# Gated long-convolution layer with normalisations and a quantised gated feed-forward network

A Trainium2 kernel in raw Bass, and a series of changes to it. Each change is traced through the code, then its result is given.

The function `plan` gives one list of steps per sequence and two more to finish the last ones, and every compute engine walks the same list, doing its own part of each step. A list interleaves the four channel blocks of sequence i with the output, normalisation and feed-forward work of the sequences before it; a block carries the running number n = CB * i + c. The tensor engine writes eight PSUM banks: four `down` banks, `gate_ps`, `up_ps` and the two shared banks `bank[0]` and `bank[1]`. For several operands that go through the tensor engine again, the scalar engine copies a bank to a high part and the vector engine subtracts that from the bank to get the low part. Counting semaphores such as `pt_lo_done` and `vt_lo_done`, awaited at counts built from n, order the reuse of banks and buffers, together with the order of each engine's queue.

## The inputs

The reference program's inputs, by name, type and shape:

~~~text
L0_attn_x: float32 [8, 512, 512]
L0_attn_in_proj_w: float32 [1536, 512]
L0_attn_in_proj_b: float32 [1536]
L0_attn_short_w: float32 [1536, 1, 3]
L0_attn_short_b: float32 [1536]
L0_attn_mlp_w0: float32 [64, 3]
L0_attn_mlp_b0: float32 [64]
L0_attn_sin_freq: float32 [1, 64]
L0_attn_mlp_w1: float32 [64, 64]
L0_attn_mlp_b1: float32 [64]
L0_attn_mlp_w2: float32 [64, 64]
L0_attn_mlp_b2: float32 [64]
L0_attn_mlp_w3: float32 [512, 64]
L0_attn_filter_bias: float32 [512]
L0_attn_out_proj_w: float32 [512, 512]
L0_attn_out_proj_b: float32 [512]
L0_ffn_wq_gate: int32 [1408, 512]
L0_ffn_s_gate: float32 [1408]
L0_ffn_wq_up: int32 [1408, 512]
L0_ffn_s_up: float32 [1408]
L0_ffn_wq_down: int32 [512, 1408]
L0_ffn_s_down: float32 [512]
~~~

## The kernel

This version passes the check below. Parts that the changes do not touch are left out, as marked.

~~~python
from contextlib import ExitStack
import concourse.bass as bass
from concourse import mybir
P = 128
NSEQ, L, D = 8, 512, 512
HID = 1408
TB = L // P
CB = D // P
HB = HID // P
TAPS = 3
ORDER = 64
EPS = 1e-5
ZERO_POINT = 128.0
V, X1, X0 = 0, 1, 2
COLS = {V: 2, X1: 1, X0: 0}
MAGIC = 12582912.0
TWO_PI = 6.283185307179586
TWO_PI_HI = 6.28125
PI_BELOW = 3.1415925
F32 = mybir.dt.float32
F32R = mybir.dt.float32r
F16 = mybir.dt.float16
BF16 = mybir.dt.bfloat16
I32 = mybir.dt.int32
ALU = mybir.AluOpType
ACT = mybir.ActivationFunctionType
def plan(i, attn, prev, ffn, tail):
    steps = [("ip", 0, V), ("conv", 0, V), ("ip", 0, X1)] * attn
    steps += [("dn", -2, HB - 1)] * tail
    steps += [("conv", 0, X1), ("v1", 0)] * attn
    steps += [("ip", 0, X0)] * attn + [("tp", -1, 0), ("ptsplit", -1, 0)] * prev + [("conv", 0, X0)] * attn
    steps += [("tv", 0), ("vsplit", 0)] * attn
    steps += [("iv", -1, 0), ("tp", -1, 1), ("ptsplit", -1, 1), ("iv", -1, 1), ("z", -1), ("resid", -1)] * prev
    steps += [("fw", 0)] * attn
    steps += [("ln2", -2, 0), ("ln2", -2, 1), ("norm2", -2, 0), ("norm2", -2, 1)] * tail
    steps += [("prod", 0, 0), ("prod", 0, 1), ("prod", 0, 2)] * attn
    steps += [("op", -1, tb) for tb in range(TB)] * prev
    ln1 = [("ln1", -1, 0), ("ln1", -1, 1)] * prev
    norm1 = [("norm1", -1, 0), ("norm1", -1, 1)] * prev
    x2t = [step for tb in range(TB) for step in (("x2t", -1, tb), ("x2split", -1, tb))] * ffn
    if not attn:
        steps += ln1 + norm1 + x2t
        for j in range(HB if ffn else 0):
            steps += [("gu", -1, j)] + [("dn", -1, j - 1)] * (j > 0) + [("h", -1, j)]
        return steps
    steps += ln1 + [("ip", 1, V), ("conv", 1, V), ("ip", 1, X1), ("conv", 1, X1), ("v1", 1)] + norm1
    steps += [("ip", 1, X0), ("tp", 0, 0), ("ptsplit", 0, 0), ("conv", 1, X0), ("tv", 1), ("vsplit", 1), ("iv", 0, 0)]
    steps += [("tp", 0, 1), ("ptsplit", 0, 1), ("iv", 0, 1), ("z", 0), ("fw", 1)]
    steps += [("prod", 1, 0)] + x2t + [("prod", 1, 1)]
    steps += [("gu", -1, 0)] * ffn + [("prod", 1, 2)]
    steps += [("h", -1, 0), ("gu", -1, 1), ("dn", -1, 0), ("h", -1, 1)] * ffn
    def gate_up(j):
        return [("gu", -1, j)] * ffn
    def hidden(j):
        return [("h", -1, j)] * ffn
    def downs(j):
        return [("dn", -1, j)] * ffn
    for c, (a, b, k, e, f) in ((2, (2, 3, 4, None, 5)), (3, (6, 7, 8, 9, 10))):
        steps += [("ip", c, V), ("conv", c, V)] + downs(a - 1) + gate_up(a)
        steps += [("ip", c, X1)] + hidden(a) + [("conv", c, X1), ("v1", c), ("tp", c - 1, 0), ("ptsplit", c - 1, 0)]
        steps += downs(a) + [("ip", c, X0), ("conv", c, X0)] + gate_up(b) + [("iv", c - 1, 0)] + hidden(b)
        steps += [("tp", c - 1, 1), ("ptsplit", c - 1, 1)] + downs(b) + gate_up(k) + [("iv", c - 1, 1)]
        steps += hidden(k) + [("z", c - 1)]
        if c == CB - 1 and i != NSEQ - 1:
            steps += [("xt", 0, 0), ("xsplit", 0, 0), ("xt", 0, 1), ("xsplit", 0, 1)]
            steps += downs(k) + [("xt", 0, 2), ("xsplit", 0, 2), ("xt", 0, 3), ("xsplit", 0, 3)]
        elif c == CB - 1:
            steps += downs(k)
        if c == CB - 1:
            steps += gate_up(e) + [("tv", c), ("vsplit", c)] + hidden(e) + downs(e)
        else:
            steps += [("tv", c), ("vsplit", c)] + downs(k)
        steps += [("fw", c), ("prod", c, 0)] + gate_up(f) + [("prod", c, 1)] + hidden(f) + [("prod", c, 2)]
    return steps
PRODUCTS = [
    [(2, 2, 0), (2, 1, 1)],
    [(0, 2, 0), (0, 2, 1)],
    [(0, 2, 2), (0, 1, 3)],
]
FIRST_TO_TARGET = {(2, 2, 0), (0, 2, 0)}
STEPS_BEFORE = [[0, 2], [5, 7], [10, 13]]
SUMS_BEFORE = [[None, 0], [None, 1], [2, 3]]
PROD_STEPS, IM_SUMS = 16, 4
BANK_B_READ, BANK_A_READ = 4, 15
def build(nc, x, win, wout, wg, wu, wd, fwd, shifted, inv, decay, z_pos, w0, w1, w2, w3, net_cols, fbias,
          conv_w, conv_cols, gate_cols, up_cols, down_row, out_row, identity, out):
    ctx = ExitStack()
    with ctx:
        def sb(name, shape, dt):
            return ctx.enter_context(nc.sbuf_tensor(name, shape, dt))
        def sem(name):
            return ctx.enter_context(nc.semaphore(name))
# ... lines 93 to 123 left out
        residual = [x_tile[:, 0, :], x_tile[:, 1, :], hid[:, :], res_extra[:, :]]
        hid_hi, hid_lo = (sb(f"hid_{n}", [P, L], F32R) for n in ("hi", "lo"))
        stats = sb("stats", [P, 2, TB, 6], F32)
        mean_gap, mean_twice, square_sum, var_eps = (
            sb(n, [P, 2, TB], F32) for n in ("mean_gap", "mean_twice", "square_sum", "var_eps"))
        rstd = sb("rstd", [P, 2, TB], F32)
        shift = sb("shift", [P, 2, TB], F32)
        down = [ctx.enter_context(nc.psum_tensor(f"down{n}", [P, D], F32)) for n in range(TB)]
        gate_ps = ctx.enter_context(nc.psum_tensor("gate_ps", [P, L], F32))
        up_ps = ctx.enter_context(nc.psum_tensor("up_ps", [P, L], F32))
        bank = [ctx.enter_context(nc.psum_tensor(f"attn{n}", [P, 512], F32)) for n in range(2)]
        proj_bank = [{V: bank[0], X1: gate_ps, X0: up_ps}] * 2 + [{V: bank[0], X1: bank[1], X0: bank[1]}] * 2
        v1t_bank = [gate_ps, gate_ps, bank[0], bank[0]]
        x2t_bank = [gate_ps, up_ps, gate_ps, up_ps]
        consts_in, taps_in, late_in = sem("consts_in"), sem("taps_in"), sem("late_in")
        decay_in = sem("decay_in")
        staged = [sem(f"staged{n}") for n in range(TB)]
        x_in = [sem(f"x_in{n}") for n in range(2)]
        res_in = [sem(f"res_in{n}") for n in range(TB)]
        stored = [sem(f"stored{n}") for n in range(TB)]
        stage_hi, stage_used, int_used = sem("stage_hi"), sem("stage_used"), sem("int_used")
        bias_step, half_set = sem("bias_step"), sem("half_set")
        net_mm, net_step, net_sin = sem("net_mm"), sem("net_step"), sem("net_sin")
        k_mm, k_done, filt_mm, filt_done = sem("k_mm"), sem("k_done"), sem("filt_mm"), sem("filt_done")
        xt_ready, ip_ready, tv_ready, fw_ready = sem("xt_ready"), sem("ip_ready"), sem("tv_ready"), sem("fw_ready")
# ... lines 149 to 162 left out
        def f32(ap):
            return ap.bitcast(F32)
# ... lines 165 to 181 left out
        NFLOAT, NCODE = len(floats), len(codes)
        def bodies(eng, run):
            run(0, plan(0, 1, 0, 0, 0))
            run(1, plan(1, 1, 1, 1, 0))
            with eng.Fori(2, NSEQ - 1) as i:
                run(i, plan(2, 1, 1, 1, 1))
            run(NSEQ - 1, plan(NSEQ - 1, 1, 1, 1, 1))
            run(NSEQ, plan(NSEQ, 0, 1, 1, 1))
            run(NSEQ + 1, plan(NSEQ + 1, 0, 0, 0, 1))
        block = ctx.enter_context(nc.Block())
        @block.sync
        def _(sp):
            def load_x(s, tb):
                n = s * TB + tb
                return sp.dma_start(x_tile[:, tb % 2, :], x[bass.ds(n * P, P), :] if not isinstance(n, int)
                                    else x[n * P:(n + 1) * P, :]).then_inc(x_in[tb % 2], 16)
            sp.dma_start(small_w[:, 1, :], w1).then_inc(consts_in, 16)
            sp.dma_start(small_w[:, 2, :], w2).then_inc(consts_in, 16)
            load_x(0, 0)
            load_x(0, 1)
            for n, (src, cols, *_) in enumerate(floats):
                if n >= TB:
                    sp.wait_ge(stage_used, n - TB + 1)
                sp.dma_start(x2[:, n % TB, :cols], src).then_inc(staged[n % TB], 16)
                if n == 4 or n == 5:
                    sp.wait_ge(xt_ready, n - 3)
                    load_x(0, n - 2)
            sp.wait_ge(filt_done, 2 * CB)
            sp.dma_start(down_scale[:, :], down_row).then_inc(late_in, 16)
            sp.dma_start(out_bias[:, :], out_row).then_inc(late_in, 16)
            for m, (src, cols, _) in enumerate(codes):
                n = NFLOAT + m
                if n - TB < NFLOAT:
                    sp.wait_ge(stage_used, n - TB + 1)
                else:
                    sp.wait_ge(int_used, n - TB - NFLOAT + 1)
                sp.dma_start(x2[:, n % TB, :cols].bitcast(I32), src).then_inc(staged[n % TB], 16)
            def run(i, steps):
                has = {(s[0], s[1]) for s in steps}
                if ("resid", -1) in steps:
                    load_residuals(i)
                if ("ln2", -2, 0) in steps:
                    store_outputs(i)
                if ("xt", 0) in has:
                    for tb in range(TB):
                        sp.wait_ge(xt_ready, TB * i + TB + tb - 1)
                        if ("resid", -1) in steps and tb < 2:
                            sp.wait_ge(ln_sum[0], TB * (i - 1) + tb + 1)
                        load_x(i + 1, tb)
            def load_residuals(i):
                s = i - 1
                for tb in range(TB):
                    if tb < 2:
                        if tb == 0:
                            sp.wait_ge(xt_ready, TB * NSEQ if isinstance(i, int) and i == NSEQ else TB * (i + 1))
                            if isinstance(i, int) and i == NSEQ:
                                sp.wait_ge(ln_sum[0], TB * s)
                    elif not (isinstance(i, int) and i == 1):
                        if tb == 2:
                            sp.wait_ge(h_lo_done, HB * s)
                        else:
                            sp.wait_ge(ln_sum[0], TB * s)
                    row = (s * TB + tb) * P
                    src = x[row:row + P, :] if isinstance(row, int) else x[bass.ds(row, P), :]
                    sp.dma_start(residual[tb], src).then_inc(res_in[tb], 16)
            def store_outputs(i):
                s = i - 2
                for tb in range(TB):
                    sp.wait_ge(ln_done[1], TB * s + tb + 1)
                    row = (s * TB + tb) * P
                    dst = out[row:row + P, :] if isinstance(row, int) else out[bass.ds(row, P), :]
                    sp.dma_start(dst, x2[:, tb, :]).then_inc(stored[tb], 16)
            bodies(sp, run)
            for tb in range(TB):
                sp.wait_ge(stored[tb], 16 * NSEQ)
        @block.scalar
        def _(act):
            A = nc.scalar.activation
# ... lines 260 to 274 left out
            def split_stage(n):
                src, cols, hi, _ = floats[n]
                act.wait_ge(staged[n % TB], 16 * (n // TB) + 16)
                A(hi, x2[:, n % TB, :cols], ACT.Copy).then_inc(stage_hi, 1)
            def xsplit(s, tb):
                act.wait_ge(xt_ready, TB * s + tb + 1)
                src = bank[tb % 2][:, :].rearrange("p (c t) -> p c t", c=CB)
                A(xT_hi[:, :, tb * P:(tb + 1) * P], src, ACT.Copy).then_inc(xt_hi_done, 1)
            for n in range(2):
                split_stage(n)
# ... lines 285 to 296 left out
            for m in range(2 * CB):
                act.wait_ge(filt_mm, m + 1)
                c, pair = m // 2, m % 2
                A(filt[:, c, 2 * pair:2 * pair + 2, :, :].rearrange("p d r f -> p (d r f)"), bank[m % 2][:, :],
                  ACT.Copy).then_inc(filt_done, 1)
            def conv(n, c, t):
                q = COLS[t] * CB + c
                dst = cv[t] if t != X0 else cx0[c % 2]
# ... lines 305 to 312 left out
                for a, b in ((0, 1), (1, 2), (2, L)):
                    last = A(dst[:, a:b], proj_bank[c][t][:, a:b], ACT.Identity, scale=taps[:, q, 2:3],
                             bias=conv_bias[:, min(a, 2), q:q + 1])
                last.then_inc(tap2_done, 1)
            def run(i, steps):
                for kind, *at in steps:
                    if kind in ("conv", "vsplit", "ptsplit", "z"):
                        c = at[0]
                        n = CB * i + c
                    if kind == "conv":
                        conv(n, c, at[1])
                    elif kind == "vsplit":
                        act.wait_ge(tv_ready, n + 1)
                        if not isinstance(n, int) or n > 0:
                            act.wait_ge(fw_ready, 2 * n)
                        A(vT_hi[:, :, :].rearrange("p a b -> p (a b)"), v1t_bank[c][:, :], ACT.Copy).then_inc(vt_hi_done, 1)
                    elif kind == "ptsplit":
                        h = at[1]
                        act.wait_ge(tp_ready, 2 * n + h + 1)
                        if not isinstance(n, int) or 2 * n + h > 0:
                            act.wait_ge(iv_ready, 2 * n + h)
                        A(pT_hi[:, :, :].rearrange("p a b -> p (a b)"), bank[0][:, :], ACT.Copy).then_inc(pt_hi_done, 1)
                    elif kind == "z":
                        cc = c % CB
                        act.wait_ge(z_done, n + 1)
                        if not isinstance(n, int) or n >= CB:
                            act.wait_ge(op_ready, n - cc)
                        A(z_hi[:, cc, :], cx0[cc % 2][:, :], ACT.Copy).then_inc(z_hi_done, 1)
                    elif kind == "xsplit":
                        tb = at[1]
# ... lines 343 to 350 left out
                    elif kind == "x2split":
                        s, tb = i + at[0], at[1]
                        act.wait_ge(x2t_ready, TB * s + tb + 1)
                        src = x2t_bank[tb][:, :].rearrange("p (c t) -> p c t", c=CB)
                        A(x2T_hi[:, :, tb * P:(tb + 1) * P], src, ACT.Copy).then_inc(x2t_hi_done, 1)
                    elif kind == "h":
                        s, j = i + at[0], at[1]
# ... lines 358 to 361 left out
                        if j == 0:
                            act.wait_ge(ln_sum[0], TB * s + 3)
                        A(hid[:, :], gate_ps[:, :], ACT.Silu, scale=gate_scale[:, j:j + 1]).then_inc(silu_done, 1)
                        act.wait_ge(h_done, m + 1)
                        if not isinstance(m, int) or m > 0:
                            act.wait_ge(dn_done, m)
                        A(hid_hi[:, :], hid[:, :], ACT.Copy).then_inc(h_hi_done, 1)
            bodies(act, run)
        @block.gpsimd
        def _(pool):
            G = nc.gpsimd
            G.memset(minus_half[:, :], -0.5).then_inc(half_set, 1)
            def convert(m0, count):
                for m in range(m0, min(m0 + count, NCODE)):
                    n, (_, cols, dst) = NFLOAT + m, codes[m]
                    pool.wait_ge(staged[n % TB], 16 * (n // TB) + 16)
                    G.tensor_scalar(dst, x2[:, n % TB, :cols].bitcast(I32), -ZERO_POINT, 1.0, ALU.add, ALU.mult)\
                     .then_inc(int_used, 1)
                return count
            def run(i, steps):
                converted = 0
                for kind, *at in steps:
# ... lines 384 to 388 left out
                    if kind == "v1":
                        pool.wait_ge(conv_done, 3 * n + 2)
                        G.tensor_tensor(cv[V][:, :], cv[V][:, :], cv[X1][:, :], ALU.mult).then_inc(v1_done, 1)
                    elif kind == "prod":
                        part = at[1]
# ... lines 394 to 433 left out
        def _(dve):
            Vv = nc.vector
            TT, STT, TS = Vv.tensor_tensor, Vv.scalar_tensor_tensor, Vv.tensor_scalar
            def split_stage(n):
                _, cols, hi, lo = floats[n]
                dve.wait_ge(stage_hi, n + 1)
                TT(lo, x2[:, n % TB, :cols], f32(hi), ALU.subtract).then_inc(stage_used, 1)
            def xsplit(s, tb):
                dve.wait_ge(xt_hi_done, TB * s + tb + 1)
                src = bank[tb % 2][:, :].rearrange("p (c t) -> p c t", c=CB)
                ts = slice(tb * P, (tb + 1) * P)
                TT(xT_lo[:, :, ts], src, f32(xT_hi[:, :, ts]), ALU.subtract).then_inc(xt_lo_done, 1)
# ... lines 446 to 480 left out
            for d in range(TB):
# ... lines 482 to 484 left out
                src = (by_re if d < 2 else by_im)[:, 4 * (d % 2):4 * (d % 2) + 4, :]
                TT(src, bank[d % 2][:, :].rearrange("p (a b) -> p a b", a=4), src, ALU.mult).then_inc(k_done, 1)
            dve.wait_ge(k_done, 1)
            TT(by_re[:1, :4, :], by_re[:1, :4, :], tmp[1][:1, :, :], ALU.add).then_inc(k_done, 1)
            for n in range(12, NFLOAT):
                split_stage(n)
            def products(n, c, part, seq, has_tail):
                if part == 0:
                    dve.wait_ge(fw_ready, 2 * n + 2)
                    if isinstance(n, int) and n == 0:
                        dve.wait_ge(filt_done, 2 * CB)
                    else:
                        dve.wait_ge(tp_ready, 2 * n)
                        dve.wait_ge(spec_done, n)
                if part == 0 and c == 0 and has_tail:
                    dve.wait_ge(ln_sum[1], TB * (seq - 1))
                for k, (j, blocks, d) in enumerate(PRODUCTS[part]):
                    u = bank[1 - j // 2][:, :2 * P * blocks].rearrange("p (a f) -> p a f", f=P)
                    rows = slice(2 * (j + d), 2 * (j + d) + 2 * blocks)
                    base = PROD_STEPS * n + STEPS_BEFORE[part][k]
                    re_k, im_k = (filt[:, c, d, r:r + 1, :].to_broadcast([P, 2 * blocks, P]) for r in range(2))
                    if (j, blocks, d) in FIRST_TO_TARGET:
                        TT(by_re[:, rows, :], u, re_k, ALU.mult).then_inc(prod_step, 1)
                        TT(by_im[:, rows, :], u, im_k, ALU.mult).then_inc(prod_step, 1)
                    else:
                        dve.wait_ge(prod_step, base)
                        TT(tmp[0][:, :2 * blocks, :], u, re_k, ALU.mult).then_inc(prod_step, 1)
                        sums = IM_SUMS * n + SUMS_BEFORE[part][k]
                        if not (isinstance(sums, int) and sums == 0):
                            dve.wait_ge(im_sum, sums)
                        TT(tmp[1][:, :2 * blocks, :], u, im_k, ALU.mult).then_inc(prod_step, 1)
                        dve.wait_ge(prod_step, base + 1)
                        TT(by_re[:, rows, :], by_re[:, rows, :], tmp[0][:, :2 * blocks, :], ALU.add)\
                            .then_inc(prod_step, 1)
            def run(i, steps):
                for kind, *at in steps:
# ... lines 521 to 523 left out
                    if kind == "conv":
                        t = at[1]
                        q = COLS[t] * CB + c
                        dst, src = cv[t] if t != X0 else cx0[c % 2], proj_bank[c][t]
                        dve.wait_ge(tap2_done, 3 * n + t + 1)
                        STT(out=dst[:, 1:], in0=src[:, :L - 1], scalar=taps[:, q, 1:2], in1=dst[:, 1:],
                            op0=ALU.mult, op1=ALU.add).then_inc(tap1_done, 1)
                        dve.wait_ge(tap1_done, 3 * n + t + 1)
                        STT(out=dst[:, 2:], in0=src[:, :L - 2], scalar=taps[:, q, 0:1], in1=dst[:, 2:],
                            op0=ALU.mult, op1=ALU.add).then_inc(conv_done, 1)
                    elif kind == "vsplit":
                        dve.wait_ge(vt_hi_done, n + 1)
                        TT(vT_lo[:, :, :].rearrange("p a b -> p (a b)"), v1t_bank[c][:, :],
                           f32(vT_hi[:, :, :]).rearrange("p a b -> p (a b)"), ALU.subtract).then_inc(vt_lo_done, 1)
                    elif kind == "prod":
                        products(n, c, at[1], i, ("ln2", -2, 0) in steps)
                    elif kind == "ptsplit":
                        h = at[1]
                        dve.wait_ge(pt_hi_done, 2 * n + h + 1)
                        TT(pT_lo[:, :, :].rearrange("p a b -> p (a b)"), bank[0][:, :],
                           f32(pT_hi[:, :, :]).rearrange("p a b -> p (a b)"), ALU.subtract).then_inc(pt_lo_done, 1)
                    elif kind == "z":
                        dve.wait_ge(iv_ready, 2 * n + 2)
                        dve.wait_ge(conv_done, 3 * n + 3)
                        y = cx0[c % 2]
                        TT(y[:, :], bank[1][:, :], y[:, :], ALU.mult).then_inc(z_done, 1)
                    elif kind == "xsplit":
                        xsplit(i + 1, at[1])
                    elif kind == "ln1":
                        s, half = i + at[0], at[1]
                        for tb in (2 * half, 2 * half + 1):
# ... lines 555 to 558 left out
                            else:
                                dve.wait_ge(stored[tb], 16 * s)
                            TT(x2[:, tb, :], down[tb][:, :], residual[tb], ALU.add).then_inc(ln_sum[0], 1)
                        moments(0, s, half)
                    elif kind == "ln2":
# ... lines 564 to 571 left out
                        else:
                            dve.wait_ge(ln_sum[1], TB * s + 2)
                        ts = [t[:, :, :].rearrange("p a b -> p (a b)") for t in tmp]
                        for k, tb in enumerate((2 * half, 2 * half + 1)):
                            TT(ts[k], down[tb][:, :], down_scale[:, :], ALU.mult).then_inc(ln2_scaled, 1)
                        for k, tb in enumerate((2 * half, 2 * half + 1)):
                            dve.wait_ge(ln2_scaled, TB * s + tb + 1)
                            TT(x2[:, tb, :], x2[:, tb, :], ts[k], ALU.add).then_inc(ln_sum[1], 1)
                        moments(1, s, half)
                    elif kind in ("norm1", "norm2"):
# ... lines 582 to 586 left out
                    elif kind == "x2split":
# ... lines 588 to 590 left out
                        ts = slice(tb * P, (tb + 1) * P)
                        TT(x2T_lo[:, :, ts], src, x2T_hi[:, :, ts], ALU.subtract).then_inc(x2t_lo_done, 1)
                    elif kind == "h":
                        s, j = i + at[0], at[1]
# ... lines 595 to 599 left out
                        dve.wait_ge(h_hi_done, m + 1)
                        TT(hid_lo[:, :], hid[:, :], f32(hid_hi[:, :]), ALU.subtract).then_inc(h_lo_done, 1)
            def moments(w, s, half):
                tbs = (2 * half, 2 * half + 1)
                for tb in tbs:
                    dve.wait_ge(ln_sum[w], TB * s + tb + 1)
                    Vv.bn_stats(stats[:, w, tb, :], x2[:, tb, :]).then_inc(ln_stats[w], 1)
                hs = slice(2 * half, 2 * half + 2)
# ... lines 608 to 618 left out
                dve.wait_ge(ln_part[w], done + 5)
                TT(var_eps[:, w, hs], square_sum[:, w, hs], mean_gap[:, w, hs], ALU.add).then_inc(ln_var[w], 1)
            bodies(dve, run)
        @block.tensor
        def _(pe):
            mm = nc.tensor.matmul
            def three(out_ap, terms):
                last, n = None, len(terms)
                for k, (ah, al, bh, bl) in enumerate(terms):
                    mm(out_ap, ah, bh, start=k == 0, stop=False)
                    mm(out_ap, ah, bl, start=False, stop=False)
                    last = mm(out_ap, al, bh, start=False, stop=k == n - 1)
                return last
            def transpose_x(s, tb):
                pe.wait_ge(x_in[tb % 2], 16 * (2 * s + tb // 2) + 16)
                for c in range(CB):
                    last = nc.tensor.transpose(bank[tb % 2][:, c * P:(c + 1) * P], x_tile[:, tb % 2, c * P:(c + 1) * P],
                                               ident[:, :])
                last.then_inc(xt_ready, 1)
            pe.wait_ge(taps_in, 80)
            for tb in range(TB):
# ... lines 640 to 644 left out
            for layer in range(3):
                rhs = down_scale[:3, :] if layer == 0 else tmp[0][:ORDER, :, :].rearrange("p a b -> p (a b)")
                lhsT = small_w[:3, 0, :] if layer == 0 else small_w[:, layer, :]
                if layer:
                    pe.wait_ge(net_sin, layer)
                mm(bank[0][:ORDER, :], lhsT, rhs, start=True, stop=True).then_inc(net_mm, 1)
            pe.wait_ge(net_sin, 3)
            for d in range(TB):
                if d >= 2:
                    pe.wait_ge(k_done, d - 1)
                mm(bank[d % 2][:, :], tmp[0][:ORDER, d, :], out_bias[:ORDER, :], start=True, stop=True).then_inc(k_mm, 1)
            pe.wait_ge(k_done, TB + 1)
            pe.wait_ge(decay_in, 16 * (TB + 3))
            for m in range(2 * CB):
# ... lines 659 to 661 left out
                for d in (2 * pair, 2 * pair + 1):
                    def k_of(e):
                        return (by_re if e < 2 else by_im)[:, 4 * (e % 2) + c, :]
                    dst = bank[m % 2][:, (d % 2) * 2 * P:(d % 2 + 1) * 2 * P]
                    last = mm(dst, k_of(d), hid[:, :2 * P], start=True, stop=d == 0)
                    if d:
                        last = mm(dst, k_of(d - 1), hid[:, 2 * P:], start=False, stop=True)
                last.then_inc(filt_mm, 1)
            def run(i, steps):
                attn = any(s[0] == "ip" for s in steps)
                for kind, *at in steps:
# ... lines 673 to 676 left out
                    if kind == "ip":
# ... lines 678 to 680 left out
                            pe.wait_ge(filt_done, 2 * CB)
                        elif t == V:
                            if c == 0:
                                pe.wait_ge(xt_lo_done, TB * (i + 1))
                            pe.wait_ge(prod_step, PROD_STEPS * (n - 1) + BANK_B_READ)
                        elif t == X1:
                            if first:
                                pe.wait_ge(stage_used, 10)
                            elif c >= 2:
                                pe.wait_ge(prod_step, PROD_STEPS * (n - 1) + BANK_A_READ)
                            elif c == 1:
                                pe.wait_ge(conv_done, 3 * n)
                                pe.wait_ge(vt_lo_done, n)
                            elif not (isinstance(i, int) and i == 1):
                                pe.wait_ge(h_done, HB * (i - 1))
                        else:
                            if first:
                                pe.wait_ge(stage_used, 14)
                            if c >= 2:
                                pe.wait_ge(conv_done, 3 * n + 2)
                        cs = slice(COLS[t] * D + c * P, COLS[t] * D + (c + 1) * P)
                        three(proj_bank[c][t][:, :], [(win_hi[:, kb, cs], win_lo[:, kb, cs], xT_hi[:, kb, :], xT_lo[:, kb, :])
                                                   for kb in range(CB)]).then_inc(ip_ready, 1)
                    elif kind == "tv":
                        pe.wait_ge(v1_done, n + 1)
                        if c >= 2:
                            pe.wait_ge(pt_lo_done, 2 * n)
                        if c == CB - 1 and ("xt", 0, 2) in steps:
                            pe.wait_ge(xt_lo_done, TB * (i + 1) + 3)
                        for j in range(TB):
                            last = nc.tensor.transpose(v1t_bank[c][:, j * P:(j + 1) * P], cv[V][:, j * P:(j + 1) * P],
                                                       ident[:, :])
                        last.then_inc(tv_ready, 1)
                    elif kind == "fw":
                        pe.wait_ge(vt_lo_done, n + 1)
                        if not first:
                            pe.wait_ge(z_done, n)
                            pe.wait_ge(pt_lo_done, 2 * n)
                        else:
                            pe.wait_ge(conv_done, 3)
                        if c == CB - 1 and ("xt", 0, 3) in steps:
                            pe.wait_ge(xt_lo_done, TB * (i + 1) + 4)
                        for j in range(TB):
                            dst = bank[1 - j // 2][:, (j % 2) * 2 * P:(j % 2 + 1) * 2 * P]
                            last = three(dst, [(vT_hi[:, j, :], vT_lo[:, j, :], fwd_hi[:, :], fwd_lo[:, :])])
                            if j % 2:
                                last.then_inc(fw_ready, 1)
                    elif kind == "tp":
                        h = at[1]
                        if h == 0:
# ... lines 731 to 735 left out
                        else:
                            pe.wait_ge(pt_lo_done, 2 * n + 1)
                        for k in range(4):
                            last = nc.tensor.transpose(bank[0][:, k * P:(k + 1) * P], by_re[:, 4 * h + k, :], ident[:, :])
                        last.then_inc(tp_ready, 1)
                    elif kind == "iv":
                        h = at[1]
                        pe.wait_ge(pt_lo_done, 2 * n + h + 1)
                        if h == 0 and c >= 1:
                            pe.wait_ge(conv_done, 3 * (n + 1) + 3)
                        for ii in range(2):
                            dst = bank[1][:, (2 * h + ii) * P:(2 * h + ii + 1) * P]
                            last = three(dst, [(pT_hi[:, 2 * ii + r, :], pT_lo[:, 2 * ii + r, :], inv_hi[:, r, :],
                                                inv_lo[:, r, :]) for r in range(2)])
                        last.then_inc(iv_ready, 1)
                    elif kind == "xt":
                        tb = at[1]
                        if tb == 0:
                            pe.wait_ge(pt_lo_done, 2 * (CB * i + CB - 1))
                        elif tb == 1:
                            pe.wait_ge(z_done, CB * i + CB - 1)
# ... lines 757 to 765 left out
                        if not (isinstance(s, int) and s == 0):
                            pe.wait_ge(ln2_scaled, TB * (s - 1) + tb + 1)
                        ts = slice(tb * P, (tb + 1) * P)
                        three(down[tb][:, :], [(z_hi[:, c, ts], z_lo[:, c, ts], wout_hi[:, c, :], wout_lo[:, c, :])
                                               for c in range(CB)]).then_inc(op_ready, 1)
                    elif kind == "x2t":
                        s, tb = i + at[0], at[1]
                        pe.wait_ge(ln_done[0], TB * s + tb + 1)
                        if tb >= 2:
                            pe.wait_ge(x2t_lo_done, TB * s + tb - 1)
                        elif attn:
                            pe.wait_ge(conv_done, 3 * (CB * i + 1) + 3)
                            pe.wait_ge(vt_lo_done, CB * i + 2)
                        else:
                            pe.wait_ge(h_done, HB * s)
                        for c in range(CB):
                            last = nc.tensor.transpose(x2t_bank[tb][:, c * P:(c + 1) * P], x2[:, tb, c * P:(c + 1) * P],
                                                       ident[:, :])
                        last.then_inc(x2t_ready, 1)
                    elif kind == "gu":
                        s, j = i + at[0], at[1]
                        m = HB * s + j
                        js = slice(j * P, (j + 1) * P)
                        if j == 0:
                            pe.wait_ge(x2t_lo_done, TB * (s + 1))
# ... lines 791 to 794 left out
                        for k in range(CB):
                            mm(gate_ps[:, :], wg_sb[:, k, js], x2T_hi[:, k, :], start=k == 0, stop=False)
                            last = mm(gate_ps[:, :], wg_sb[:, k, js], x2T_lo[:, k, :], start=False, stop=k == CB - 1)
                        last.then_inc(gate_ready, 1)
                        if j > 0:
                            pe.wait_ge(h_done, m)
                        for k in range(CB):
                            mm(up_ps[:, :], wu_sb[:, k, js], x2T_hi[:, k, :], start=k == 0, stop=False)
                            last = mm(up_ps[:, :], wu_sb[:, k, js], x2T_lo[:, k, :], start=False, stop=k == CB - 1)
                        last.then_inc(up_ready, 1)
                    elif kind == "dn":
                        s, j = i + at[0], at[1]
                        m = HB * s + j
                        pe.wait_ge(h_lo_done, m + 1)
                        if j == 0:
                            pe.wait_ge(ln_sum[0], TB * (s + 1))
                        for tb in range(TB):
                            ts = slice(tb * P, (tb + 1) * P)
                            mm(down[tb][:, :], hid_hi[:, ts], wd_sb[:, j, :], start=j == 0, stop=False)
                            last = mm(down[tb][:, :], hid_lo[:, ts], wd_sb[:, j, :], start=False, stop=j == HB - 1)
                        last.then_inc(dn_done, 1)
            bodies(pe, run)
def shape_constants():
# ... lines 818 to 836 left out
    def columns(v, n):
        return v.reshape(n, P).T
# ... lines 839 to 851 left out
ORDER_OF_ARGUMENTS = ["x", "win", "wout", "wg", "wu", "wd", "fwd", "shifted", "inv", "decay", "z_pos", "w0", "w1", "w2",
                      "w3", "net_cols", "fbias", "conv_w", "conv_cols", "gate_cols", "up_cols", "down_row", "out_row",
                      "identity"]
def kernel(**inputs):
    import concourse.bacc as _bacc
    from concourse import mybir as _mybir
    from concourse.bass_utils import run_bass_kernel_spmd as _run
    arrays = {**shape_constants(), **layouts(inputs)}
    nc = _bacc.Bacc("TRN2", target_bir_lowering=False, num_devices=1, dynamic_dma_scratch_size=1024)
    args = [nc.dram_tensor(f"in_{n}", arrays[n].shape, _mybir.dt.from_np(arrays[n].dtype), kind="ExternalInput").ap()
            for n in ORDER_OF_ARGUMENTS]
    out = nc.dram_tensor("out", (NSEQ * L, D), _mybir.dt.float32, kind="ExternalOutput").ap()
    build(nc, *args, out)
    r = _run(nc, [{f"in_{n}": arrays[n] for n in ORDER_OF_ARGUMENTS}], core_ids=[0])
    return r.results[0]["out"].reshape(NSEQ, L, D)
~~~

## The check

Each version is built for the chip and then run in the instruction-level simulator with its race detector on. The run must end, and the outputs must be finite and agree with the reference within bounds. A version can fail by a data race (a PSUM bank conflict among them), a semaphore race, a deadlock, NaN or inf, wrong values, a read of memory that it has not written, or a refusal by the build. The simulator fills memory that was never written with NaN and refuses most reads of bytes that still belong to an earlier tile.

## Change 1, to the kernel above

~~~diff
--- before.py
+++ after.py
@@ -28,10 +28,10 @@
     steps = [("ip", 0, V), ("conv", 0, V), ("ip", 0, X1)] * attn
     steps += [("dn", -2, HB - 1)] * tail
     steps += [("conv", 0, X1), ("v1", 0)] * attn
-    steps += [("ip", 0, X0)] * attn + [("tp", -1, 0), ("ptsplit", -1, 0)] * prev + [("conv", 0, X0)] * attn
-    steps += [("tv", 0), ("vsplit", 0)] * attn
+    steps += [("tp", -1, 0), ("ptsplit", -1, 0)] * prev
+    steps += [("ip", 0, X0), ("conv", 0, X0)] * attn
     steps += [("iv", -1, 0), ("tp", -1, 1), ("ptsplit", -1, 1), ("iv", -1, 1), ("z", -1), ("resid", -1)] * prev
-    steps += [("fw", 0)] * attn
+    steps += [("tv", 0), ("vsplit", 0), ("fw", 0)] * attn
     steps += [("ln2", -2, 0), ("ln2", -2, 1), ("norm2", -2, 0), ("norm2", -2, 1)] * tail
     steps += [("prod", 0, 0), ("prod", 0, 1), ("prod", 0, 2)] * attn
     steps += [("op", -1, tb) for tb in range(TB)] * prev
@@ -59,13 +59,14 @@
         steps += [("ip", c, V), ("conv", c, V)] + downs(a - 1) + gate_up(a)
         steps += [("ip", c, X1)] + hidden(a) + [("conv", c, X1), ("v1", c), ("tp", c - 1, 0), ("ptsplit", c - 1, 0)]
         steps += downs(a) + [("ip", c, X0), ("conv", c, X0)] + gate_up(b) + [("iv", c - 1, 0)] + hidden(b)
-        steps += [("tp", c - 1, 1), ("ptsplit", c - 1, 1)] + downs(b) + gate_up(k) + [("iv", c - 1, 1)]
-        steps += hidden(k) + [("z", c - 1)]
+        steps += [("tp", c - 1, 1), ("ptsplit", c - 1, 1)] + downs(b) + gate_up(k) + [("iv", c - 1, 1), ("z", c - 1)]
         if c == CB - 1 and i != NSEQ - 1:
-            steps += [("xt", 0, 0), ("xsplit", 0, 0), ("xt", 0, 1), ("xsplit", 0, 1)]
+            steps += [("xt", 0, 0), ("xsplit", 0, 0)] + hidden(k) + [("xt", 0, 1), ("xsplit", 0, 1)]
             steps += downs(k) + [("xt", 0, 2), ("xsplit", 0, 2), ("xt", 0, 3), ("xsplit", 0, 3)]
-        elif c == CB - 1:
-            steps += downs(k)
+        else:
+            steps += hidden(k)
+            if c == CB - 1:
+                steps += downs(k)
         if c == CB - 1:
             steps += gate_up(e) + [("tv", c), ("vsplit", c)] + hidden(e) + downs(e)
         else:
@@ -133,7 +134,6 @@
         up_ps = ctx.enter_context(nc.psum_tensor("up_ps", [P, L], F32))
         bank = [ctx.enter_context(nc.psum_tensor(f"attn{n}", [P, 512], F32)) for n in range(2)]
         proj_bank = [{V: bank[0], X1: gate_ps, X0: up_ps}] * 2 + [{V: bank[0], X1: bank[1], X0: bank[1]}] * 2
-        v1t_bank = [gate_ps, gate_ps, bank[0], bank[0]]
         x2t_bank = [gate_ps, up_ps, gate_ps, up_ps]
         consts_in, taps_in, late_in = sem("consts_in"), sem("taps_in"), sem("late_in")
         decay_in = sem("decay_in")
@@ -234,8 +234,6 @@
                     if tb < 2:
                         if tb == 0:
                             sp.wait_ge(xt_ready, TB * NSEQ if isinstance(i, int) and i == NSEQ else TB * (i + 1))
-                            if isinstance(i, int) and i == NSEQ:
-                                sp.wait_ge(ln_sum[0], TB * s)
                     elif not (isinstance(i, int) and i == 1):
                         if tb == 2:
                             sp.wait_ge(h_lo_done, HB * s)
@@ -325,7 +323,7 @@
                         act.wait_ge(tv_ready, n + 1)
                         if not isinstance(n, int) or n > 0:
                             act.wait_ge(fw_ready, 2 * n)
-                        A(vT_hi[:, :, :].rearrange("p a b -> p (a b)"), v1t_bank[c][:, :], ACT.Copy).then_inc(vt_hi_done, 1)
+                        A(vT_hi[:, :, :].rearrange("p a b -> p (a b)"), bank[0][:, :], ACT.Copy).then_inc(vt_hi_done, 1)
                     elif kind == "ptsplit":
                         h = at[1]
                         act.wait_ge(tp_ready, 2 * n + h + 1)
@@ -533,7 +531,7 @@
                             op0=ALU.mult, op1=ALU.add).then_inc(conv_done, 1)
                     elif kind == "vsplit":
                         dve.wait_ge(vt_hi_done, n + 1)
-                        TT(vT_lo[:, :, :].rearrange("p a b -> p (a b)"), v1t_bank[c][:, :],
+                        TT(vT_lo[:, :, :].rearrange("p a b -> p (a b)"), bank[0][:, :],
                            f32(vT_hi[:, :, :]).rearrange("p a b -> p (a b)"), ALU.subtract).then_inc(vt_lo_done, 1)
                     elif kind == "prod":
                         products(n, c, at[1], i, ("ln2", -2, 0) in steps)
@@ -690,7 +688,6 @@
                                 pe.wait_ge(prod_step, PROD_STEPS * (n - 1) + BANK_A_READ)
                             elif c == 1:
                                 pe.wait_ge(conv_done, 3 * n)
-                                pe.wait_ge(vt_lo_done, n)
                             elif not (isinstance(i, int) and i == 1):
                                 pe.wait_ge(h_done, HB * (i - 1))
                         else:
@@ -703,19 +700,18 @@
                                                    for kb in range(CB)]).then_inc(ip_ready, 1)
                     elif kind == "tv":
                         pe.wait_ge(v1_done, n + 1)
-                        if c >= 2:
+                        if not first:
                             pe.wait_ge(pt_lo_done, 2 * n)
                         if c == CB - 1 and ("xt", 0, 2) in steps:
                             pe.wait_ge(xt_lo_done, TB * (i + 1) + 3)
                         for j in range(TB):
-                            last = nc.tensor.transpose(v1t_bank[c][:, j * P:(j + 1) * P], cv[V][:, j * P:(j + 1) * P],
+                            last = nc.tensor.transpose(bank[0][:, j * P:(j + 1) * P], cv[V][:, j * P:(j + 1) * P],
                                                        ident[:, :])
                         last.then_inc(tv_ready, 1)
                     elif kind == "fw":
                         pe.wait_ge(vt_lo_done, n + 1)
                         if not first:
                             pe.wait_ge(z_done, n)
-                            pe.wait_ge(pt_lo_done, 2 * n)
                         else:
                             pe.wait_ge(conv_done, 3)
                         if c == CB - 1 and ("xt", 0, 3) in steps:
@@ -775,7 +771,6 @@
                             pe.wait_ge(x2t_lo_done, TB * s + tb - 1)
                         elif attn:
                             pe.wait_ge(conv_done, 3 * (CB * i + 1) + 3)
-                            pe.wait_ge(vt_lo_done, CB * i + 2)
                         else:
                             pe.wait_ge(h_done, HB * s)
                         for c in range(CB):
~~~

The change moves several steps in `plan`, puts the `tv` and `vsplit` data in `bank[0]` for every `c`, and edits waits in `tv`, `fw`, `ip`, `x2t` and `load_residuals`. Two things are to be checked: whether the `pt_lo_done` count that `tv` awaits is reachable from steps ahead of it in every plan, and whether `load_residuals` at `NSEQ` overwrites `x_tile` only after `ln1` has read it.

`pt_lo_done` rises by one per `ptsplit` on the vector engine. In plan(1), `tv` 0 has n = 4 and awaits 8; the new order puts `("ptsplit", -1, 1)` ahead of it. Block 1 is not reordered: its list runs `("tp", 0, 0), ("ptsplit", 0, 0), ("conv", 1, X0), ("tv", 1), ("vsplit", 1), ("iv", 0, 0)`, then `("tp", 0, 1)`. In plan(0) `tv` 1 has n = 1 and is not `first`, so it awaits 2.

One `ptsplit` is ahead, giving 1. The second increment needs `pt_hi_done` 2, which needs `tp_ready` 2 from `("tp", 0, 1)`, queued behind `tv` 1 on the tensor engine. The scalar and vector engines stand at `vsplit` 1, awaiting `tv_ready` 2 and `vt_hi_done` 2. The circle is closed.

`residual[0]` and `residual[1]` are `x_tile`. Sequence 6's load awaited `xt_ready` 32, and sequence 7's load at `NSEQ` now awaits only the same 32. The removed wait for `ln_sum[0]` 28 held it until `ln1` had read sequence 6's rows. That second fault is a race, but plan(0) deadlocks long before it.

Verdict: it deadlocks.

Result: the version deadlocked.

~~~text
DeadlockException: Deadlock detected!
simulate(): machine quiescent with 47 timeline(s) still parked — deadlock:
  core 0 I-128: parked on SemWait { wait: SyncWait { sync_type: semaphore, id: 120, ant_name: Some("int_used"), wait_mode: sem_ge_imm, wait_value: Some(13), wait_reg: None }, receive_overhead_ns: 0 }
  core 0 I-1470: parked on SemWait { wait: SyncWait { sync_type: semaphore, id: 151, ant_name: Some("z_hi_done"), wait_mode: sem_ge_imm, wait_value: Some(1), wait_reg: None }, receive_overhead_ns: 35 }
  core 0 I-1472: parked on DeviceAcquire { device: Engine { engine: Pool, component: WAIT_STAGE }, role: OTHER, parts: DeviceParts { mask: 65535, mode: 0 } }
  core 0 I-1474: parked on DeviceAcquire { device: Engine { engine: Pool, component: WAIT_STAGE }, role: OTHER, parts: DeviceParts { mask: 65535, mode: 0 } }
[cut]
~~~

## Change 2, to the kernel above

~~~diff
--- before.py
+++ after.py
@@ -28,10 +28,10 @@
     steps = [("ip", 0, V), ("conv", 0, V), ("ip", 0, X1)] * attn
     steps += [("dn", -2, HB - 1)] * tail
     steps += [("conv", 0, X1), ("v1", 0)] * attn
-    steps += [("ip", 0, X0)] * attn + [("tp", -1, 0), ("ptsplit", -1, 0)] * prev + [("conv", 0, X0)] * attn
-    steps += [("tv", 0), ("vsplit", 0)] * attn
+    steps += [("tp", -1, 0), ("ptsplit", -1, 0)] * prev
+    steps += [("ip", 0, X0), ("conv", 0, X0)] * attn
     steps += [("iv", -1, 0), ("tp", -1, 1), ("ptsplit", -1, 1), ("iv", -1, 1), ("z", -1), ("resid", -1)] * prev
-    steps += [("fw", 0)] * attn
+    steps += [("tv", 0), ("vsplit", 0), ("fw", 0)] * attn
     steps += [("ln2", -2, 0), ("ln2", -2, 1), ("norm2", -2, 0), ("norm2", -2, 1)] * tail
     steps += [("prod", 0, 0), ("prod", 0, 1), ("prod", 0, 2)] * attn
     steps += [("op", -1, tb) for tb in range(TB)] * prev
@@ -43,9 +43,10 @@
         for j in range(HB if ffn else 0):
             steps += [("gu", -1, j)] + [("dn", -1, j - 1)] * (j > 0) + [("h", -1, j)]
         return steps
-    steps += ln1 + [("ip", 1, V), ("conv", 1, V), ("ip", 1, X1), ("conv", 1, X1), ("v1", 1)] + norm1
-    steps += [("ip", 1, X0), ("tp", 0, 0), ("ptsplit", 0, 0), ("conv", 1, X0), ("tv", 1), ("vsplit", 1), ("iv", 0, 0)]
-    steps += [("tp", 0, 1), ("ptsplit", 0, 1), ("iv", 0, 1), ("z", 0), ("fw", 1)]
+    steps += [("ip", 1, V), ("conv", 1, V), ("ip", 1, X1), ("conv", 1, X1), ("v1", 1), ("ip", 1, X0),
+              ("tp", 0, 0), ("ptsplit", 0, 0)] + ln1[:1]
+    steps += [("conv", 1, X0), ("iv", 0, 0)] + ln1[1:]
+    steps += [("tp", 0, 1), ("ptsplit", 0, 1)] + norm1 + [("iv", 0, 1), ("z", 0), ("tv", 1), ("vsplit", 1), ("fw", 1)]
     steps += [("prod", 1, 0)] + x2t + [("prod", 1, 1)]
     steps += [("gu", -1, 0)] * ffn + [("prod", 1, 2)]
     steps += [("h", -1, 0), ("gu", -1, 1), ("dn", -1, 0), ("h", -1, 1)] * ffn
@@ -59,13 +60,14 @@
         steps += [("ip", c, V), ("conv", c, V)] + downs(a - 1) + gate_up(a)
         steps += [("ip", c, X1)] + hidden(a) + [("conv", c, X1), ("v1", c), ("tp", c - 1, 0), ("ptsplit", c - 1, 0)]
         steps += downs(a) + [("ip", c, X0), ("conv", c, X0)] + gate_up(b) + [("iv", c - 1, 0)] + hidden(b)
-        steps += [("tp", c - 1, 1), ("ptsplit", c - 1, 1)] + downs(b) + gate_up(k) + [("iv", c - 1, 1)]
-        steps += hidden(k) + [("z", c - 1)]
+        steps += [("tp", c - 1, 1), ("ptsplit", c - 1, 1)] + downs(b) + gate_up(k) + [("iv", c - 1, 1), ("z", c - 1)]
         if c == CB - 1 and i != NSEQ - 1:
-            steps += [("xt", 0, 0), ("xsplit", 0, 0), ("xt", 0, 1), ("xsplit", 0, 1)]
+            steps += [("xt", 0, 0), ("xsplit", 0, 0)] + hidden(k) + [("xt", 0, 1), ("xsplit", 0, 1)]
             steps += downs(k) + [("xt", 0, 2), ("xsplit", 0, 2), ("xt", 0, 3), ("xsplit", 0, 3)]
-        elif c == CB - 1:
-            steps += downs(k)
+        else:
+            steps += hidden(k)
+            if c == CB - 1:
+                steps += downs(k)
         if c == CB - 1:
             steps += gate_up(e) + [("tv", c), ("vsplit", c)] + hidden(e) + downs(e)
         else:
@@ -133,7 +135,6 @@
         up_ps = ctx.enter_context(nc.psum_tensor("up_ps", [P, L], F32))
         bank = [ctx.enter_context(nc.psum_tensor(f"attn{n}", [P, 512], F32)) for n in range(2)]
         proj_bank = [{V: bank[0], X1: gate_ps, X0: up_ps}] * 2 + [{V: bank[0], X1: bank[1], X0: bank[1]}] * 2
-        v1t_bank = [gate_ps, gate_ps, bank[0], bank[0]]
         x2t_bank = [gate_ps, up_ps, gate_ps, up_ps]
         consts_in, taps_in, late_in = sem("consts_in"), sem("taps_in"), sem("late_in")
         decay_in = sem("decay_in")
@@ -325,7 +326,7 @@
                         act.wait_ge(tv_ready, n + 1)
                         if not isinstance(n, int) or n > 0:
                             act.wait_ge(fw_ready, 2 * n)
-                        A(vT_hi[:, :, :].rearrange("p a b -> p (a b)"), v1t_bank[c][:, :], ACT.Copy).then_inc(vt_hi_done, 1)
+                        A(vT_hi[:, :, :].rearrange("p a b -> p (a b)"), bank[0][:, :], ACT.Copy).then_inc(vt_hi_done, 1)
                     elif kind == "ptsplit":
                         h = at[1]
                         act.wait_ge(tp_ready, 2 * n + h + 1)
@@ -533,7 +534,7 @@
                             op0=ALU.mult, op1=ALU.add).then_inc(conv_done, 1)
                     elif kind == "vsplit":
                         dve.wait_ge(vt_hi_done, n + 1)
-                        TT(vT_lo[:, :, :].rearrange("p a b -> p (a b)"), v1t_bank[c][:, :],
+                        TT(vT_lo[:, :, :].rearrange("p a b -> p (a b)"), bank[0][:, :],
                            f32(vT_hi[:, :, :]).rearrange("p a b -> p (a b)"), ALU.subtract).then_inc(vt_lo_done, 1)
                     elif kind == "prod":
                         products(n, c, at[1], i, ("ln2", -2, 0) in steps)
@@ -690,7 +691,6 @@
                                 pe.wait_ge(prod_step, PROD_STEPS * (n - 1) + BANK_A_READ)
                             elif c == 1:
                                 pe.wait_ge(conv_done, 3 * n)
-                                pe.wait_ge(vt_lo_done, n)
                             elif not (isinstance(i, int) and i == 1):
                                 pe.wait_ge(h_done, HB * (i - 1))
                         else:
@@ -703,19 +703,18 @@
                                                    for kb in range(CB)]).then_inc(ip_ready, 1)
                     elif kind == "tv":
                         pe.wait_ge(v1_done, n + 1)
-                        if c >= 2:
+                        if not first:
                             pe.wait_ge(pt_lo_done, 2 * n)
                         if c == CB - 1 and ("xt", 0, 2) in steps:
                             pe.wait_ge(xt_lo_done, TB * (i + 1) + 3)
                         for j in range(TB):
-                            last = nc.tensor.transpose(v1t_bank[c][:, j * P:(j + 1) * P], cv[V][:, j * P:(j + 1) * P],
+                            last = nc.tensor.transpose(bank[0][:, j * P:(j + 1) * P], cv[V][:, j * P:(j + 1) * P],
                                                        ident[:, :])
                         last.then_inc(tv_ready, 1)
                     elif kind == "fw":
                         pe.wait_ge(vt_lo_done, n + 1)
                         if not first:
                             pe.wait_ge(z_done, n)
-                            pe.wait_ge(pt_lo_done, 2 * n)
                         else:
                             pe.wait_ge(conv_done, 3)
                         if c == CB - 1 and ("xt", 0, 3) in steps:
@@ -775,7 +774,6 @@
                             pe.wait_ge(x2t_lo_done, TB * s + tb - 1)
                         elif attn:
                             pe.wait_ge(conv_done, 3 * (CB * i + 1) + 3)
-                            pe.wait_ge(vt_lo_done, CB * i + 2)
                         else:
                             pe.wait_ge(h_done, HB * s)
                         for c in range(CB):
~~~

The change reorders steps throughout `plan`, moves the `tv` and `vsplit` data to `bank[0]` for every `c`, widens the `pt_lo_done` wait in `tv`, and removes waits in `ip`, `fw` and `x2t`. Two things are to be checked: whether the `pt_lo_done` count that `tv` awaits is reachable in every plan, and whether the remaining waits order every reuse of `bank[0]` and `gate_ps` after its last read.

`pt_lo_done` rises once per `ptsplit`. `tv` 0 of plan(0) is `first` and skips the wait. `tv` 1 there awaits 2, with `("ptsplit", 0, 0)` and `("ptsplit", 0, 1)` both ahead. In plan(1), `tv` 0 has n = 4 and awaits 8, with `("ptsplit", -1, 1)` ahead. For c = 2 and 3, `("ptsplit", c - 1, 1)` precedes `tv`. Plans without `attn` hold no `tv`, so every count is reachable.

In `bank[0]`, `tv` follows the `ptsplit` reads by `pt_lo_done` 2n, block 0's `conv` reads by `v1_done` 1, and the last block's `xsplit` by its `xt_lo_done` wait. `vsplit` reads `bank[0]` after `tv_ready` n + 1, and `fw` awaits `vt_lo_done` n + 1 before overwriting it. The `pt_lo_done` wait removed from `fw` is already met at `tv` on the same queue.

`gate_ps` no longer holds `tv` data; for c = 0 and 1 `conv` X1 reads it. `ip` X1 of c = 1 awaits `conv_done` 3n, and `x2t` awaits all three convolutions of block 1. Plan(1)'s first `ip` X1 follows plan(0)'s `tv` 1, whose `v1_done` 2 implies `conv_done` 5.

Verdict: it passes the check.

Result: the version passed the check.

## Change 3, on top of change 2

~~~diff
--- before.py
+++ after.py
@@ -60,14 +60,13 @@
         steps += [("ip", c, V), ("conv", c, V)] + downs(a - 1) + gate_up(a)
         steps += [("ip", c, X1)] + hidden(a) + [("conv", c, X1), ("v1", c), ("tp", c - 1, 0), ("ptsplit", c - 1, 0)]
         steps += downs(a) + [("ip", c, X0), ("conv", c, X0)] + gate_up(b) + [("iv", c - 1, 0)] + hidden(b)
-        steps += [("tp", c - 1, 1), ("ptsplit", c - 1, 1)] + downs(b) + gate_up(k) + [("iv", c - 1, 1), ("z", c - 1)]
+        steps += [("tp", c - 1, 1), ("ptsplit", c - 1, 1)] + downs(b) + gate_up(k) + [("iv", c - 1, 1)]
+        steps += hidden(k) + [("z", c - 1)]
         if c == CB - 1 and i != NSEQ - 1:
-            steps += [("xt", 0, 0), ("xsplit", 0, 0)] + hidden(k) + [("xt", 0, 1), ("xsplit", 0, 1)]
+            steps += [("xt", 0, 0), ("xsplit", 0, 0), ("xt", 0, 1), ("xsplit", 0, 1)]
             steps += downs(k) + [("xt", 0, 2), ("xsplit", 0, 2), ("xt", 0, 3), ("xsplit", 0, 3)]
-        else:
-            steps += hidden(k)
-            if c == CB - 1:
-                steps += downs(k)
+        elif c == CB - 1:
+            steps += downs(k)
         if c == CB - 1:
             steps += gate_up(e) + [("tv", c), ("vsplit", c)] + hidden(e) + downs(e)
         else:
~~~

The change moves `hidden(k)` in `plan` ahead of `("z", c - 1)` for the last two channel blocks, and keeps the `xt` and `xsplit` steps of the last block together in pairs. Two things are to be checked: whether the waits of `h`, `z` and `xsplit` can all be met in the new order on every engine, and whether `xt` writes `bank[1]` only after `z` has read it.

The compute engines walk the list in one order, with `gate_up(k)`, `("iv", c - 1, 1)`, `hidden(k)`, `("z", c - 1)`, then `xt`. In `h`, the scalar engine awaits `dn_done` m, which `downs(b)` with b = k - 1 (3 for 4, 7 for 8) raises ahead of `gate_up(k)`. Its `h_done` wait and the vector engine's `h_hi_done` wait meet within the one step. `z` awaits `iv_ready` 2n + 2 and `conv_done` 3n + 3, both from earlier steps. Each `xsplit` awaits the `xt_ready` of the `xt` just before it. No wait points to a later step, and `downs(k)` still follows `hidden(k)`.

`bank[1]` is read in `z` by the vector engine's `TT(y[:, :], bank[1][:, :], y[:, :], ALU.mult)`, which raises `z_done`. For c - 1 = 2 that brings the count to CB * i + 3. `xt` with tb = 0 writes `bank[0]`; tb = 1, the first to write `bank[1]`, awaits `z_done` CB * i + CB - 1, the same count. The vector engine reaches `z` after `hidden(k)`, which needs no `xt`, so the wait is met; tb = 3 follows on the tensor queue.

Verdict: it passes the check.

Result: the version passed the check.
